# A change to a kernel

A Trainium2 kernel in Tile. Each change is traced through the code before it is run; then its result is given, and at the end why.

## The kernel

This version passes the check below. Parts that the changes do not touch are left out, as marked.

~~~python
from contextlib import ExitStack
import concourse.bass as bass
import concourse.tile as tile
from concourse import mybir
from concourse.masks import make_identity
from concourse._compat import with_exitstack
F32 = mybir.dt.float32
BF16 = mybir.dt.bfloat16
I32 = mybir.dt.int32
AF = mybir.ActivationFunctionType
ALU = mybir.AluOpType
AX = mybir.AxisListType
AFTER = mybir.DependencyInfo(mybir.DependencyClass.Sync, mybir.DependencyReason.DATA)
P = 128
# ... lines 15 to 18 left out
def kernel_body(
    ctx: ExitStack,
    tc: tile.TileContext,
    x: bass.AP,
    a_wq: bass.AP,
    a_wk: bass.AP,
    a_wv: bass.AP,
    a_wo: bass.AP,
    g1: bass.AP,
    g2: bass.AP,
    w_down: bass.AP,
    f_wq: bass.AP,
    f_wk: bass.AP,
    f_wv: bass.AP,
    w_up: bass.AP,
    router_w: bass.AP,
    w1: bass.AP,
    w2: bass.AP,
    w3: bass.AP,
    rope_a: bass.AP,
    rope_f: bass.AP,
    out: bass.AP,
):
    nc = tc.nc
    B, T, D = x.shape
    NT = T // P
    L = w_down.shape[1]
# ... lines 46 to 48 left out
    E, _, F = w1.shape
    FC = F // P
    GB = B // 2
    GT = GB * NT
    const = ctx.enter_context(tc.tile_pool(name="const", bufs=1))
    keep = ctx.enter_context(tc.tile_pool(name="keep", bufs=1))
    work = ctx.enter_context(tc.tile_pool(name="work", bufs=2))
    deep = ctx.enter_context(tc.tile_pool(name="deep", bufs=4))
    stat = ctx.enter_context(tc.tile_pool(name="stat", bufs=2))
    dram = ctx.enter_context(tc.tile_pool(name="dram", bufs=1, space=bass.MemoryType.DRAM))
    ps2 = ctx.enter_context(tc.tile_pool(name="ps2", bufs=3, space=bass.MemoryType.PSUM))
    ps1 = ctx.enter_context(tc.tile_pool(name="ps1", bufs=1, space=bass.MemoryType.PSUM))
    po1 = ctx.enter_context(tc.tile_pool(name="po1", bufs=1, space=bass.MemoryType.PSUM))
    def wide(name):
        return ps2.tile([P, 2, 512], F32, tag="wide", name=name)
    def bank(name):
        return ps1.tile([P, 512], F32, tag="bank", name=name)
    x_all = keep.tile([P, B * NT, D], F32, name="x_all")
    for b in range(B):
# ... lines 68 to 71 left out
    wqk = const.tile([P, 2, 2, D], F32, name="wqk")
    for i, w in enumerate((a_wq, a_wk)):
        nc.scalar.dma_start(out=wqk[:, i, 0, :], in_=w[0])
        nc.scalar.dma_start(out=wqk[:, i, 1, 0 : D // 2], in_=w[0][:, D // 2 : D])
        nc.scalar.dma_start(out=wqk[:, i, 1, D // 2 : D], in_=w[0][:, 0 : D // 2])
    ropea = const.tile([P, 2, T], F32, name="ropea")
    nc.scalar.dma_start(out=ropea, in_=rope_a)
    wv = const.tile([P, D], F32, name="wv")
    nc.scalar.dma_start(out=wv, in_=a_wv[0])
    wo = const.tile([P, D], F32, name="wo")
    nc.scalar.dma_start(out=wo, in_=a_wo[0])
    wdown = const.tile([P, L], F32, name="wdown")
    nc.gpsimd.dma_start(out=wdown, in_=w_down)
    wqkv = const.tile([L, 3, L], F32, name="wqkv")
    for i, w in enumerate((f_wq, f_wk, f_wv)):
        nc.gpsimd.dma_start(out=wqkv[:, i, :], in_=w)
    wup = const.tile([L, D], F32, name="wup")
    nc.gpsimd.dma_start(out=wup, in_=w_up)
    wr = const.tile([P, E], F32, name="wr")
    nc.gpsimd.dma_start(out=wr, in_=router_w)
    g1c = const.tile([P, 1], F32, name="g1c")
    nc.gpsimd.dma_start(out=g1c, in_=g1.rearrange("(p o) -> p o", o=1))
    g2c = const.tile([P, 1], F32, name="g2c")
    nc.gpsimd.dma_start(out=g2c, in_=g2.rearrange("(p o) -> p o", o=1))
    ropef = const.tile([P, NT, 2, HD], F32, name="ropef")
    nc.gpsimd.dma_start(out=ropef, in_=rope_f.rearrange("(t p) s d -> p t s d", p=P))
    w13s = const.tile([P, E, 2, F], F32, name="w13s")
    w2s = const.tile([P, E, FC, D], F32, name="w2s")
    for s in range(2):
        es = slice(s * E // 2, (s + 1) * E // 2)
        nc.sync.dma_start(out=w13s[:, es, 0, :], in_=w1[es].rearrange("e d f -> d e f"))
        nc.sync.dma_start(out=w13s[:, es, 1, :], in_=w3[es].rearrange("e d f -> d e f"))
        nc.sync.dma_start(
            out=w2s[:, es, :, :], in_=w2[es].rearrange("e (c f) d -> f e c d", f=P)
        )
    ident = const.tile([P, P], F32, name="ident")
    make_identity(nc, ident)
    ident_bf = const.tile([P, P], BF16, name="ident_bf")
    nc.vector.tensor_copy(ident_bf, ident)
    def causal(name, dtype, fill, queries_on_partitions):
        m = const.tile([P, P], dtype, name=name)
        nc.gpsimd.memset(m, 0.0)
        sign = 1 if queries_on_partitions else -1
        nc.gpsimd.affine_select(
# ... lines 116 to 119 left out
            base=0,
            pattern=[[-sign, P]],
            channel_multiplier=sign,
# ... lines 123 to 127 left out
    order = const.tile([P, E], F32, name="order")
    for e in range(E):
        nc.gpsimd.memset(order[:, e : e + 1], float(E - e))
    earlier = const.tile([P, P], BF16, name="earlier")
    nc.gpsimd.memset(earlier, 1.0)
    nc.gpsimd.affine_select(
        out=earlier,
        in_=earlier,
        compare_op=ALU.is_gt,
        fill=0.0,
        base=0,
        pattern=[[1, P]],
        channel_multiplier=-1,
    )
    every = const.tile([P, P], BF16, name="every")
    nc.gpsimd.memset(every, 1.0)
    upto = const.tile([P, E, E], F32, name="upto")
    nc.gpsimd.memset(upto, 1.0)
    nc.gpsimd.affine_select(
        out=upto,
        in_=upto,
        compare_op=ALU.is_ge,
        fill=0.0,
        base=0,
# ... lines 152 to 158 stand in the diff
    nc.vector.tensor_copy(count, count_i)
    rows_to = const.tile([P, MOST], F32, name="rows_to")
    nc.vector.tensor_scalar(rows_to, count, float(P), None, ALU.mult)
    def ring(name, n, width, dtype, ones):
        pads = []
        for i in range(n):
            pad = keep.tile([P, NT, 4, width], dtype, name=f"{name}{i}")
            nc.gpsimd.memset(pad, 0.0)
            if ones(i) is not None:
                nc.gpsimd.memset(pad[:, :, :, ones(i)], 1.0)
            pads.append(pad)
        return pads
    qpads = ring("qpad", 3, HR, BF16, lambda i: None)
# ... lines 172 to 201 stand in the diff
        nc.vector.reciprocal(dst, sd)
    def ln_stats(src, n0, tag, n=GT):
        st = stat.tile([P, n, 6], F32, tag="bnst", name=f"bnst_{tag}_{n0}")
        mv = stat.tile([P, n, 2], F32, tag=f"mv_{tag}", name=f"mv_{tag}_{n0}")
        for i in range(n):
            nc.vector.bn_stats(st[:, i, :], src[:, n0 + i, :])
        for i in range(n):
            nc.vector.bn_aggr(mv[:, i, :], st[:, i, :])
        ve = stat.tile([P, n], F32, tag="ve", name=f"ve_{tag}_{n0}")
        nc.vector.tensor_scalar(ve, mv[:, :, 1], EPS, None, ALU.add)
        rstd = stat.tile([P, n], F32, tag=f"rstd_{tag}", name=f"rstd_{tag}_{n0}")
        root(rstd, ve)
        return mv, rstd
    def ln_apply(dst, src, st, i):
        mv, rstd = st
        nc.vector.tensor_scalar(
            dst, src, mv[:, i, 0:1], rstd[:, i : i + 1], ALU.subtract, ALU.mult
        )
    def rms_stats(src, n0, tag, n=GT):
        ss = stat.tile([P, n], F32, tag="ss", name=f"ss_{tag}_{n0}")
        for i in range(n):
            sq = work.tile([P, D], F32, tag="sq", name=f"sq_{tag}_{n0}_{i}", bufs=1)
            nc.scalar.activation(
                sq, src[:, n0 + i, :], AF.Square, accum_out=ss[:, i : i + 1]
            )
        ve = stat.tile([P, n], F32, tag="ve", name=f"vr_{tag}_{n0}")
        nc.vector.tensor_scalar(ve, ss, 1.0 / D, EPS, ALU.mult, ALU.add)
        rs = stat.tile([P, n], F32, tag=f"rms_{tag}", name=f"rms_{tag}_{n0}")
        root(rs, ve)
        return rs
    def transposed(src, name, rows=P):
        ps = bank(name)
        for t in range(NT):
            nc.tensor.transpose(ps[:rows, t * P : (t + 1) * P], src[:, t, :], ident)
        return ps
    def attn_front(b, st):
        xn = work.tile([P, NT, D], F32, tag="xn", name=f"xn_{b}")
        for t in range(NT):
            ln_apply(xn[:, t, :], x_all[:, b * NT + t, :], st, (b % GB) * NT + t)
        ps = transposed(xn, f"xnT_ps_{b}")
        xnT = work.tile([P, T], F32, tag="xnT", name=f"xnT_{b}")
        nc.scalar.copy(xnT, ps)
        roped = []
        for i in range(2):
            pq = wide(f"pq_{b}_{i}")
            for s in range(2):
                nc.tensor.matmul(pq[:, s, :], wqk[:, i, s, :], xnT, start=True, stop=True)
            two = deep.tile([P, 2, T], F32, tag="pk", name=f"two_{b}_{i}", bufs=5)
            nc.vector.tensor_tensor(two, pq, ropea, ALU.mult)
            r = work.tile([P, T], F32, tag=f"roped{i}", name=f"roped_{b}_{i}")
            nc.gpsimd.tensor_tensor(r, two[:, 0, :], two[:, 1, :], ALU.add)
            roped.append(r)
        pv = bank(f"pv_{b}")
        for t in range(NT):
            nc.tensor.matmul(
                pv[:, t * P : (t + 1) * P], xnT[:, t * P : (t + 1) * P], wv, start=True, stop=True
            )
        v = work.tile([P, NT, D], F32, tag="v", name=f"v_{b}")
        nc.scalar.copy(v, pv.rearrange("p (t d) -> p t d", d=D))
        return roped[0], roped[1], v
    def attn_back(b, q, k, v):
        probs = []
        sums = work.tile([P, NT], F32, tag="sums", name=f"sums_{b}")
        for half in range(NT // 2):
            sc = wide(f"sc_{b}_{half}")
            for i in range(2):
# ... lines 268 to 272 left out
                nc.tensor.matmul(sc[:, i, t * P : n], ident, mask_a, start=False, stop=True)
            for i in range(2):
                t = 2 * half + i
                n = (t + 1) * P
                nmax = deep.tile([P, 1], F32, tag="nmax", name=f"nmax_{b}_{t}")
                nc.vector.tensor_reduce(nmax, sc[:, i, :n], AX.X, ALU.max, negate=True)
                p = deep.tile([P, T], F32, tag="p", name=f"p_{b}_{t}")
# ... lines 280 to 282 left out
                probs.append(p)
        pT = work.tile([P, NT, T], F32, tag="pT", name=f"pT_{b}", bufs=1)
        for t in range(NT):
            ps = bank(f"pT_ps_{b}_{t}")
            for j in range(t + 1):
                nc.tensor.transpose(
                    ps[:, j * P : (j + 1) * P], probs[t][:, j * P : (j + 1) * P], ident
                )
            nc.vector.tensor_copy(
                pT[:, 0 : t + 1, t * P : (t + 1) * P],
                ps.rearrange("p (j c) -> p j c", c=P)[:, 0 : t + 1, :],
            )
        po = bank(f"po_{b}")
        for j in range(NT):
            nc.tensor.matmul(
                po[:, j * P :], v[:, j, :], pT[:, j, j * P :], start=(j == 0), stop=(j == NT - 1)
            )
        oT = work.tile([P, T], F32, tag="oT", name=f"oT_{b}")
        nc.scalar.copy(oT, po)
        rinv = work.tile([P, NT], F32, tag="rinv", name=f"rinv_{b}")
        nc.vector.reciprocal(rinv, sums)
        pr = bank(f"pr_{b}")
        for t in range(NT):
            nc.tensor.matmul(
                pr[:, t * P : (t + 1) * P], oT[:, t * P : (t + 1) * P], wo, start=True, stop=True
            )
        nc.vector.tensor_tensor(
            h_all[:, b * NT : (b + 1) * NT, :],
            pr.rearrange("p (t d) -> p t d", d=D),
            rinv.unsqueeze(2).to_broadcast([P, NT, D]),
            ALU.mult,
        )
    def between(gr):
        n0 = gr * GT
        st = ln_stats(h_all, n0, "r")
        for i in range(GT):
            ln_apply(h_all[:, n0 + i, :], h_all[:, n0 + i, :], st, i)
        for b in range(GB):
            n = slice(n0 + b * NT, n0 + (b + 1) * NT)
            nc.gpsimd.tensor_tensor(x_all[:, n, :], x_all[:, n, :], h_all[:, n, :], ALU.add)
        st = ln_stats(x_all, n0, "h")
        for i in range(GT):
            ln_apply(h_all[:, n0 + i, :], x_all[:, n0 + i, :], st, i)
        return rms_stats(h_all, n0, "h")
    def split(thirds, x, shape, tag, name, bufs):
        a, b, c = thirds
        nc.gpsimd.tensor_copy(a, x)
        r = work.tile(shape, F32, tag=tag, name=name, bufs=bufs)
        nc.gpsimd.tensor_tensor(r, x, a, ALU.subtract)
        yield
# ... lines 333 to 335 left out
    def ffn_front(b, rs):
        hs = work.tile([P, NT, D], F32, tag="xn", name=f"hs_{b}")
        for t in range(NT):
            i = (b % GB) * NT + t
            nc.vector.tensor_scalar(
                hs[:, t, :], h_all[:, b * NT + t, :], rs[:, i : i + 1], None, ALU.mult
            )
        yield
        ps = transposed(hs, f"hT_ps_{b}")
        hT = work.tile([P, T], F32, tag="xnT", name=f"hT_{b}")
        nc.scalar.activation(hT, ps, AF.Copy, scale=g1c)
        yield
        pc = bank(f"pc_{b}")
        nc.tensor.matmul(pc[:L, :], wdown, hT, start=True, stop=True)
        cT = work.tile([L, T], F32, tag="cT", name=f"cT_{b}")
# ... lines 351 to 397 left out
    class Unit:
# ... lines 399 to 404 left out
        def rows(self, pad, first, step):
# ... lines 406 to 412 left out
        def queries(self):
            self.qpad = qpads[self.n % len(qpads)]
            self.rows(self.qpad, 0, 0)
        def keys(self):
            self.kpad = kpads[self.n % len(kpads)]
            self.rows(self.kpad, H, HD)
# ... lines 419 to 423 left out
        def turned(self, pad, tag, engine, bufs):
            ps = ps1.tile([P, 2, T], BF16, tag="bank", name=f"{tag}_{self.name}_ps")
            for pair in range(2):
                for t in range(NT):
                    nc.tensor.transpose(
                        ps[:, pair, t * P : (t + 1) * P],
# ... lines 430 to 432 left out
            sb = deep.tile([P, 2, T], BF16, tag=tag, name=f"{tag}_{self.name}", bufs=bufs)
            if engine is nc.scalar:
                nc.scalar.copy(sb, ps)
            else:
                nc.vector.tensor_copy(sb, ps)
# ... lines 438 to 445 left out
        def rowwise(self, t, pairs):
            n = (t + 1) * P
            sc = self.sc[t, pairs] = wide(f"sm_{self.name}_{t}_{pairs[0]}")
            for c, pair in enumerate(pairs):
                for i in range(2):
                    at = slice(i * HR, i * HR + S9)
                    nc.tensor.matmul(
                        sc[:, i, c * n : (c + 1) * n],
                        self.qT[at, pair, t * P : n],
                        self.kT[at, pair, :n],
# ... lines 456 to 458 left out
        def highest(self, t, pairs):
            n, w = (t + 1) * P, len(pairs)
            sc = self.sc.pop((t, pairs))
            for i in range(2):
                nc.tensor.matmul(
                    sc[:, i, : w * n].rearrange("p (c n) -> p c n", n=n)[:, :, t * P : n],
                    ident_bf,
                    mask_q.unsqueeze(1).to_broadcast([P, w, P]),
# ... lines 467 to 469 left out
            nc.vector.tensor_reduce(
                self.nm[:, t, :].rearrange("p (c i) -> p i c", i=2)[:, :, pairs[0] : pairs[0] + w],
                sc[:, :, : w * n].rearrange("p i (c n) -> p i c n", n=n),
                AX.X,
# ... lines 474 to 486 left out
        def columnwise(self, parts):
            sc = self.sc[parts] = wide(f"sT_{self.name}_{parts[0][0]}_{parts[0][1]}")
            c = 0
            for j, pair in parts:
                n = T - j * P
                for i in range(2):
                    at = slice(i * HR, i * HR + S9 + 3)
                    nc.tensor.matmul(
                        sc[:, i, c : c + n],
                        self.kT[at, pair, j * P : (j + 1) * P],
                        self.mT[at, pair, j * P :],
# ... lines 498 to 501 left out
        def weights(self, parts):
            sc = self.sc.pop(parts)
            p = deep.tile(
                [P, 2, T], F32, tag="pk", name=f"pk_{self.name}_{parts[0][0]}_{parts[0][1]}", bufs=5
            )
            c = 0
            for j, pair in parts:
                last, c = c, c + T - j * P
                self.p[j, pair] = p[:, :, last:c]
            blocks = sc[:, :, : last + P].rearrange("p i (c n) -> p i c n", n=P)
            for i in range(2):
                nc.tensor.matmul(
                    blocks[:, i, :: max(last // P, 1), :],
                    ident_bf,
                    mask_k.unsqueeze(1).to_broadcast([P, len(parts), P]),
# ... lines 517 to 519 left out
            nc.scalar.activation(p[:, :, :c], sc[:, :, :c], AF.Exp, scale=HD**-0.5)
        def weigh(self, j):
            if (self.g, j) == (0, 0):
                made[self.b] += (po1.tile([P, T], F32, tag="po", name=f"po_{self.b}"),)
# ... lines 524 to 532 left out
    def ffn_back(b):
        po = made.pop(b)[2]
        oT = work.tile([P, T], F32, tag="oT", name=f"foT_{b}")
        nc.scalar.copy(oT, po)
        yield
        pn = bank(f"pn_{b}")
        for t in range(NT):
            nc.tensor.transpose(pn[:, t * P : (t + 1) * P], oT[:, t * P : (t + 1) * P], ident)
# ... lines 541 to 543 left out
        o_nat = work.tile([P, NT, L], F32, tag="o_nat", name=f"o_nat_{b}", bufs=1)
        nc.vector.tensor_tensor(
            o_nat.rearrange("p t (h d) -> p (t h) d", d=HD),
            pn8[:, :, 0:HD],
            rinv.unsqueeze(2).to_broadcast([P, NT * H, HD]),
            ALU.mult,
        )
        yield
        yield
        ps = transposed(o_nat, f"onT_ps_{b}", rows=L)
        onT = work.tile([L, T], F32, tag="cT", name=f"onT_{b}")
        nc.scalar.copy(onT, ps[:L, :])
        yield
        pu = bank(f"pu_{b}")
        for t in range(NT):
            nc.tensor.matmul(
                pu[:, t * P : (t + 1) * P], onT[:, t * P : (t + 1) * P], wup, start=True, stop=True
            )
        n = slice(b * NT, (b + 1) * NT)
# ... lines 563 to 605 stand in the diff
        probs = tmp("probs")
        nc.scalar.activation(probs, logits, AF.Exp)
        yield
        total = one("total")
        red(total, probs, AX.X, ALU.add)
        rtotal = one("rtotal")
        nc.vector.reciprocal(rtotal, total)
        tt(probs, probs, spread(rtotal), ALU.mult)
        def first_of_largest(src, c):
            m = one(f"m{c}")
            red(m, src, AX.X, ALU.max)
            eq = tmp("eq")
            tt(eq, src, spread(m), ALU.is_equal)
# ... lines 619 to 735 stand in the diff
            w = len(pairs[s])
            ph = wide(f"ph_{g.name}_{s}")
            for i, k in enumerate(pairs[s]):
                nc.tensor.matmul(
                    ph[:, i, :],
                    xTs[s][:, i * P : (i + 1) * P],
                    w13s[:, bass.ds(ids[k], 1), :, :].rearrange("p e s f -> p (e s f)"),
                    start=True,
                    stop=True,
                )
            sil = deep.tile([P, 2, F], F32, tag="p", name=f"sil_{g.name}_{s}")
            nc.scalar.activation(sil[:, :w, :], ph[:, :w, :F], AF.Silu)
            hids[s] = deep.tile([P, 2, F], F32, tag="p", name=f"hid_{g.name}_{s}")
            nc.vector.tensor_tensor(hids[s][:, :w, :], sil[:, :w, :], ph[:, :w, F:], ALU.mult)
        def turn_hidden(s):
            w = len(pairs[s])
            ps = wide(f"hT_ps_{g.name}_{s}").rearrange("p a (c n) -> p a c n", n=P)[:, 0:1, :, :]
            ps = ps.rearrange("p a c n -> p (a c) n")
            for i in range(w):
                for c in range(FC):
                    nc.tensor.transpose(
                        ps[:, i * FC + c, :], hids[s][:, i, c * P : (c + 1) * P], ident
                    )
# ... lines 759 to 765 stand in the diff
                    nc.tensor.matmul(
                        py[:, i * P : (i + 1) * P],
                        hTs[s][:, i * FC + c, :],
                        w2s[:, bass.ds(ids[k], 1), c, :].rearrange("p e d -> p (e d)"),
# ... lines 770 to 780 stand in the diff
        for s in range(-2, n + 1):
            if s % 2 == 0:
                load((s + 2) // 2 + 2) if s >= -2 else None
            for stage, at in ((turn, s + 2), (hidden, s + 1), (turn_hidden, s), (answers, s - 1)):
# ... lines 785 to 875 stand in the diff
    sts = [ln_stats(x_all, 0, "x")]
    roots = []
    front = attn_front(0, sts[0])
    sts.append(ln_stats(x_all, GT, "x"))
    for b in range(B):
        after = attn_front(b + 1, sts[(b + 1) // GB]) if b + 1 < B else None
        attn_back(b, *front)
        front = after
        if b == GB:
            roots.append(between(0))
    for _ in ffn_front(0, roots[0]):
        pass
    roots.append(between(1))
    side, later = [], []
    def step(tasks):
        while tasks:
            try:
                return next(tasks[0])
            except StopIteration:
                tasks.pop(0)
    def aside():
        step(side)
        step(later)
    N = B * NG
    units = [Unit(n) for n in range(N)]
    def period(n):
        def of(i):
            return units[i] if 0 <= i < N else None
        before, u, v, w = of(n - 1), of(n), of(n + 1), of(n + 2)
        A, C, AC = (0,), (1,), (0, 1)
        if u and u.g == 2 and u.b + 2 < B:
            side.append(ffn_front(u.b + 2, roots[(u.b + 2) // GB]))
# ... lines 908 to 913 left out
        if before:
            before.weigh(1)
            before.weigh(3)
# ... lines 917 to 921 left out
        if before:
            before.weigh(2)
            if before.g == NG - 1:
                side.insert(0, ffn_back(before.b))
        aside()
        if v:
            v.rowwise(2, A)
        if u:
            u.columnwise(((0, 0),))
            u.weights(((0, 0),))
        if v:
            v.highest(2, A)
        if w:
            w.keys()
        aside()
        if v:
            v.rowwise(2, C)
        if u:
            u.columnwise(((0, 1),))
            u.weights(((0, 1),))
        if v:
# ... lines 943 to 948 stand in the diff
            u.columnwise(((1, 0), (3, 0)))
            u.weights(((1, 0), (3, 0)))
        if v:
            v.highest(1, AC)
        aside()
        if v:
            v.rowwise(0, AC)
        if u:
            u.columnwise(((1, 1), (3, 1)))
            u.weights(((1, 1), (3, 1)))
        if v:
            v.highest(0, AC)
# ... lines 961 to 966 stand in the diff
            u.weigh(0)
        aside()
    with tc.manual_schedule():
        side.append(ffn_front(1, roots[0]))
        for w in units[:1]:
            w.values()
            w.queries()
            w.keys()
            w.turn_q()
            w.turn_k()
        for n in range(-1, N + 1):
# ... lines 978 to 993 stand in the diff
    "L0_attn_x",
    "L0_attn_wq",
    "L0_attn_wk",
    "L0_attn_wv",
    "L0_attn_wo",
    "L0_ffn_g1",
    "L0_ffn_g2",
    "L0_ffn_w_down",
    "L0_ffn_wq",
    "L0_ffn_wk",
    "L0_ffn_wv",
    "L0_ffn_w_up",
    "L0_ffn_router_w",
    "L0_ffn_w1",
    "L0_ffn_w2",
    "L0_ffn_w3",
]
_OUTS = [((8, 512, 128), "float32")]
def _tables(length, width, head):
# ... lines 1013 to 1019 left out
    mult = f(width ** (-0.5))
    rope_a = np.stack([np.concatenate([cos, cos]), np.concatenate([-sin, sin])], axis=1) * mult
    inv = (f(1.0) / np.power(f(10000.0), np.arange(0, head, 2, dtype=f) / f(head))).astype(f)
    ang = (pos[:, None] * inv[None, :]).astype(f)
    cos, sin = np.repeat(np.cos(ang), 2, axis=1), np.repeat(np.sin(ang), 2, axis=1)
    sin[:, 0::2] *= -1
    rope_f = np.stack([cos, sin], axis=1)
    return np.ascontiguousarray(rope_a, dtype=f), np.ascontiguousarray(rope_f, dtype=f)
def kernel(**inputs):
# ... lines 1029 to 1031 left out
    from concourse import mybir as _mybir
    from concourse.bass_utils import run_bass_kernel_spmd as _run
    nc = _bacc.Bacc("TRN2", target_bir_lowering=False, num_devices=1)
    arrays, args = {}, []
    _, length, width = inputs["L0_attn_x"].shape
    rope_a, rope_f = _tables(length, width, inputs["L0_ffn_wq"].shape[0] // 16)
    given = [(name, inputs[name]) for name in _INS] + [("rope_a", rope_a), ("rope_f", rope_f)]
    for name, value in given:
        a = _np.ascontiguousarray(value)
        arrays[f"in_{name}_dram"] = a
        args.append(nc.dram_tensor(f"in_{name}_dram", a.shape, _mybir.dt.from_np(a.dtype), kind="ExternalInput").ap())
    for i, (shape, dtype) in enumerate(_OUTS):
        dt = _mybir.dt.from_np(_np.dtype(dtype))
        args.append(nc.dram_tensor(f"out_{i}_dram", shape, dt, kind="ExternalOutput").ap())
# ... lines 1046 to 1048 left out
    got = tuple(r.results[0][f"out_{i}_dram"] for i in range(len(_OUTS)))
    return got[0]
~~~

## The check

Each version is built for the chip and then run in the instruction-level simulator with its race detector on. The run must end, and the outputs must be finite and agree with the reference within bounds. A version can fail by a data race, a semaphore race, a deadlock, NaN or inf, wrong values, a read of memory that it has not written, or a refusal by the build. The simulator fills memory that was never written with NaN and refuses most reads of bytes that still belong to an earlier tile. Tile gives a tile its slot at its first write; tiles of one tag take their slots in the order in which the code first writes them, while other ready work may be reordered; a deadlock over slots is found when the kernel is built.

## Change 1, to the kernel above

~~~diff
--- before.py
+++ after.py
@@ -152,7 +152,7 @@
         pattern=[[1, E], [-1, E]],
         channel_multiplier=0,
     )
-    MOST = 2 * GT + E
+    MOST = 2 * B * NT
     count_i = const.tile([P, MOST], I32, name="count_i")
     nc.gpsimd.iota(count_i, pattern=[[1, MOST]], base=0, channel_multiplier=0)
     count = const.tile([P, MOST], F32, name="count")
@@ -172,30 +172,45 @@
     kpads = ring("kpad", 2, HR, BF16, lambda i: slice(S9, S9 + 3))
     vpads = ring("vpad", NG, HP, F32, lambda i: slice(i * 2 * HD + HD, i * 2 * HD + HD + 1))
     h_all = keep.tile([P, B * NT, D], F32, name="h_all")
-    pos_all = keep.tile([P, B * NT, 2], I32, name="pos_all")
-    gate_all = keep.tile([P, B * NT, 2], F32, name="gate_all")
+    DR = D + 2
     class Group:
         def __init__(self, batches):
             self.batches = batches
             self.name = str(batches[0])
             self.n0, self.n = batches[0] * NT, len(batches) * NT
-            self.tiles = (2 * self.n * P + E * (P - 1)) // P
-            self.xs = dram.tile([self.tiles * P, D], F32, name=f"xs_{self.name}")
-            self.ys = dram.tile([self.tiles * P, D], F32, name=f"ys_{self.name}")
+            n = self.n
+            self.tiles = (2 * n * P + E * (P - 1)) // P
+            self.xs = dram.tile([self.tiles * P, DR], F32, name=f"xs_{self.name}")
+            self.ys = dram.tile([(2 * n + 1) * P, D], F32, name=f"ys_{self.name}")
             self.ids = keep.tile([P, self.tiles], I32, name=f"ids_{self.name}")
-            self.sent = []
-    groups = [Group(range(0, GB)), Group(range(GB, B - 1))]
-    none = const.tile([P, D], F32, name="none")
-    nc.gpsimd.memset(none, 0.0)
-    for g in groups:
-        for k in range(0, g.tiles, 4):
-            m = min(4, g.tiles - k)
-            nc.sync.dma_start(
-                out=g.xs[k * P : (k + m) * P].rearrange("(m p) d -> p m d", p=P),
-                in_=none.unsqueeze(1).to_broadcast([P, m, D]),
-            )
-    tT_last = keep.tile([P, T], F32, name="tT_last")
-    gate_last = keep.tile([P, NT, E], F32, name="gate_last")
+            self.back = keep.tile([P, 2 * n + 1], I32, name=f"back_{self.name}")
+            nc.gpsimd.iota(self.back, pattern=[[P, 2 * n + 1]], base=0, channel_multiplier=1)
+            self.chosen = keep.tile([P, n + 1, E], BF16, name=f"chosen_{self.name}")
+            nc.vector.memset(self.chosen[:, n, :], 0.0)
+            self.ones = keep.tile([P, 2, n, E], BF16, name=f"ones_{self.name}")
+            self.gates = keep.tile([P, 2, n], F32, name=f"gates_{self.name}")
+            self.rms = keep.tile([P, n], F32, name=f"rms_{self.name}")
+            none = const.tile([P, DR], F32, name=f"none_{self.name}")
+            nc.vector.memset(none[:, : D + 1], 0.0)
+            nc.vector.tensor_copy(none[:, D + 1 :].bitcast(I32), self.back[:, 2 * n :])
+            for k in range(0, self.tiles, 4):
+                m = min(4, self.tiles - k)
+                nc.sync.dma_start(
+                    out=self.xs[k * P : (k + m) * P].rearrange("(m p) d -> p m d", p=P),
+                    in_=none.unsqueeze(1).to_broadcast([P, m, DR]),
+                )
+            self.sent, self.answered = [], []
+    groups = [Group(range(0, B - 2)), Group(range(B - 2, B))]
+    of_batch = {b: g for g in groups for b in g.batches}
+    spacer = const.tile([P, 1], F32, name="spacer")
+    def alone(ins, key, seen):
+        tc.declare_no_dep(ins, group=key, reason="rows of their own")
+        tc.add_to_no_dep_group(key, ins)
+        seen.append(ins)
+        nc.gpsimd.memset(spacer, 0.0)
+    def behind_all(ins, seen):
+        for other in seen:
+            tc.add_manual_dep(ins, other.name, AFTER, reason="rows of every transfer")
     def root(dst, src):
         sd = stat.tile([P, src.shape[1]], F32, tag="sd", name="sd")
         nc.scalar.activation(sd, src, AF.Sqrt)
@@ -563,43 +578,38 @@
         nc.vector.tensor_tensor(
             h_all[:, n, :], h_all[:, n, :], pu.rearrange("p (t d) -> p t d", d=D), ALU.add
         )
-        for g in groups:
-            if b == g.batches[-1]:
-                later.append(route(g.batches, g))
-    def route(batches, group):
-        n0, n = batches[0] * NT, len(batches) * NT
-        rs = rms_stats(h_all, n0, "t", n)
-        yield
-        def normed(dst, i):
-            nc.vector.tensor_scalar(dst, h_all[:, n0 + i, :], rs[:, i : i + 1], None, ALU.mult)
-        logits = work.tile([P, n, E], F32, tag="logits", name=f"logits_{n0}")
-        for b in batches:
-            i0 = b * NT - n0
-            ts = work.tile([P, NT, D], F32, tag="xn", name=f"ts_{b}")
-            for t in range(NT):
-                normed(ts[:, t, :], i0 + t)
-            yield
-            ps = transposed(ts, f"tT_ps_{b}")
-            tT = work.tile([P, T], F32, tag="xnT", name=f"tT_{b}") if group else tT_last
-            nc.scalar.activation(tT, ps, AF.Copy, scale=g2c)
-            yield
-            pl = bank(f"pl_{b}")
-            for t in range(NT):
-                nc.tensor.matmul(
-                    pl[:, t * E : (t + 1) * E], tT[:, t * P : (t + 1) * P], wr, start=True, stop=True
-                )
-            nc.vector.tensor_copy(
-                logits[:, i0 : i0 + NT, :], pl[:, : NT * E].rearrange("p (t e) -> p t e", e=E)
-            )
-            yield
+        later.append(route(b))
+    tt, red = nc.vector.tensor_tensor, nc.vector.tensor_reduce
+    def normed(dst, n, rs, i):
+        nc.vector.tensor_scalar(dst, h_all[:, n, :], rs[:, i : i + 1], None, ALU.mult)
+    def route(b):
+        g = of_batch[b]
+        n0, i0 = b * NT, b * NT - g.n0
+        at = slice(i0, i0 + NT)
+        rs = rms_stats(h_all, n0, "t", NT)
+        ts = work.tile([P, NT, D], F32, tag="xn", name=f"ts_{b}")
+        for t in range(NT):
+            normed(ts[:, t, :], n0 + t, rs, t)
+        yield
+        nc.vector.tensor_copy(g.rms[:, at], rs)
+        ps = transposed(ts, f"tT_ps_{b}")
+        tT = work.tile([P, T], F32, tag="xnT", name=f"tT_{b}")
+        nc.scalar.activation(tT, ps, AF.Copy, scale=g2c)
+        yield
+        pl = bank(f"pl_{b}")
+        for t in range(NT):
+            nc.tensor.matmul(
+                pl[:, t * E : (t + 1) * E], tT[:, t * P : (t + 1) * P], wr, start=True, stop=True
+            )
         def tmp(tag):
-            return work.tile([P, n, E], F32, tag=tag, name=f"{tag}_{n0}", bufs=1)
+            return work.tile([P, NT, E], F32, tag=tag, name=f"{tag}_{b}", bufs=1)
         def one(tag):
-            return work.tile([P, n], F32, tag=tag, name=f"{tag}_{n0}", bufs=1)
+            return work.tile([P, NT], F32, tag=tag, name=f"{tag}_{b}", bufs=1)
         def spread(a):
-            return a.unsqueeze(2).to_broadcast([P, n, E])
-        orders = order.unsqueeze(1).to_broadcast([P, n, E])
-        tt, red = nc.vector.tensor_tensor, nc.vector.tensor_reduce
+            return a.unsqueeze(2).to_broadcast([P, NT, E])
+        orders = order.unsqueeze(1).to_broadcast([P, NT, E])
+        logits = tmp("logits")
+        nc.vector.tensor_copy(logits, pl[:, : NT * E].rearrange("p (t e) -> p t e", e=E))
         top = one("top")
         red(top, logits, AX.X, ALU.max)
         tt(logits, logits, spread(top), ALU.subtract)
@@ -619,117 +629,116 @@
             tt(eq, eq, orders, ALU.mult)
             f = one("f")
             red(f, eq, AX.X, ALU.max)
-            oh = tmp(f"oh{c}")
-            tt(oh, eq, spread(f), ALU.is_equal)
-            return m, oh
-        yield
-        m1, oh1 = first_of_largest(probs, 1)
+            tt(g.ones[:, c, at, :], eq, spread(f), ALU.is_equal)
+            return m
+        m1 = first_of_largest(probs, 0)
         yield
         rest = tmp("rest")
-        nc.vector.scalar_tensor_tensor(rest, oh1, -2.0, probs, ALU.mult, ALU.add)
-        m2, oh2 = first_of_largest(rest, 2)
-        yield
+        nc.vector.scalar_tensor_tensor(rest, g.ones[:, 0, at, :], -2.0, probs, ALU.mult, ALU.add)
+        m2 = first_of_largest(rest, 1)
         both = one("both")
         tt(both, m1, m2, ALU.add)
         rm = one("rm")
         nc.vector.reciprocal(rm, both)
-        if not group:
-            tt(oh1, oh1, oh2, ALU.add)
-            tt(oh1, oh1, probs, ALU.mult)
-            tt(gate_last, oh1, spread(rm), ALU.mult)
-            return
         for c, m in enumerate((m1, m2)):
-            tt(gate_all[:, n0 : n0 + n, c], m, rm, ALU.mult)
-        chosen = work.tile([P, n + 1, E], BF16, tag="chosen", name=f"chosen_{n0}", bufs=1)
-        tt(chosen[:, :n, :], oh1, oh2, ALU.add)
-        nc.vector.memset(chosen[:, n, :], 0.0)
-        yield
-        pc = bank(f"before_{n0}")[:, : (n + 1) * E].rearrange("p (i e) -> p i e", e=E)
-        nc.tensor.matmul(pc, earlier, chosen, start=True, stop=False)
+            tt(g.gates[:, c, at], m, rm, ALU.mult)
+        tt(g.chosen[:, at, :], g.ones[:, 0, at, :], g.ones[:, 1, at, :], ALU.add)
+        yield
+        if b == g.batches[-1]:
+            yield from sort(g)
+    def sort(g):
+        n, k = g.n, g.tiles
+        pc = bank(f"before_{g.name}")[:, : (n + 1) * E].rearrange("p (i e) -> p i e", e=E)
+        nc.tensor.matmul(pc, earlier, g.chosen, start=True, stop=False)
         for i in range(n):
             nc.tensor.matmul(
                 pc[:, i + 1 :, :],
                 every,
-                chosen[:, i, :].unsqueeze(1).to_broadcast([P, n - i, E]),
+                g.chosen[:, i, :].unsqueeze(1).to_broadcast([P, n - i, E]),
                 start=False,
                 stop=(i == n - 1),
             )
-        before = work.tile([P, n + 1, E], F32, tag="before", name=f"placed_{n0}", bufs=1)
+        before = work.tile([P, n + 1, E], F32, tag="before", name=f"placed_{g.name}", bufs=1)
         nc.vector.tensor_copy(before, pc)
         full = before[:, n, :]
         yield
-        cmp = work.tile([P, E, n], F32, tag="cmp", name=f"cmp_{n0}", bufs=1)
+        cmp = work.tile([P, E, n], F32, tag="cmp", name=f"cmp_{g.name}", bufs=1)
         tt(
             cmp,
             full.unsqueeze(2).to_broadcast([P, E, n]),
             rows_to[:, :n].unsqueeze(1).to_broadcast([P, E, n]),
             ALU.is_gt,
         )
-        tiles = stat.tile([P, E], F32, tag="tiles", name=f"tiles_{n0}", bufs=1)
+        tiles = stat.tile([P, E], F32, tag="tiles", name=f"tiles_{g.name}", bufs=1)
         red(tiles, cmp, AX.X, ALU.add)
-        part = work.tile([P, E, E], F32, tag="part", name=f"part_{n0}", bufs=1)
+        part = work.tile([P, E, E], F32, tag="part", name=f"part_{g.name}", bufs=1)
         tt(part, upto, tiles.unsqueeze(1).to_broadcast([P, E, E]), ALU.mult)
-        ends = stat.tile([P, E], F32, tag="ends", name=f"ends_{n0}", bufs=1)
+        ends = stat.tile([P, E], F32, tag="ends", name=f"ends_{g.name}", bufs=1)
         red(ends, part, AX.X, ALU.add)
-        first = stat.tile([P, E], F32, tag="first", name=f"first_{n0}", bufs=1)
+        first = stat.tile([P, E], F32, tag="first", name=f"first_{g.name}", bufs=1)
         tt(first, ends, tiles, ALU.subtract)
         nc.vector.tensor_scalar(first, first, float(P), None, ALU.mult)
-        place = tmp("place")
-        tt(place, before[:, :n, :], first.unsqueeze(1).to_broadcast([P, n, E]), ALU.add)
-        yield
-        row = work.tile([P, 2, n], F32, tag="row", name=f"row_{n0}", bufs=1)
-        for c, oh in enumerate((oh1, oh2)):
-            tt(oh, oh, place, ALU.mult)
-            red(row[:, c, :], oh, AX.X, ALU.add)
-        k = group.tiles
-        past = work.tile([P, k, E - 1], F32, tag="past", name=f"past_{n0}", bufs=1)
+        place = before[:, :n, :]
+        tt(place, place, first.unsqueeze(1).to_broadcast([P, n, E]), ALU.add)
+        yield
+        row = work.tile([P, 2, n], F32, tag="row", name=f"row_{g.name}", bufs=1)
+        at = work.tile([P, n, E], F32, tag="cmp", name=f"at_{g.name}", bufs=1)
+        for c in range(2):
+            tt(at, g.ones[:, c], place, ALU.mult)
+            red(row[:, c, :], at, AX.X, ALU.add)
+        rows = work.tile([P, 2, n], I32, tag="rows", name=f"rows_{g.name}", bufs=1)
+        nc.vector.tensor_copy(rows, row)
+        yield
+        past = work.tile([P, k, E - 1], F32, tag="past", name=f"past_{g.name}", bufs=1)
         tt(
             past,
             ends[:, : E - 1].unsqueeze(1).to_broadcast([P, k, E - 1]),
             count[:, :k].unsqueeze(2).to_broadcast([P, k, E - 1]),
             ALU.is_le,
         )
-        idf = work.tile([P, k], F32, tag="idf", name=f"idf_{n0}", bufs=1)
+        idf = work.tile([P, k], F32, tag="idf", name=f"idf_{g.name}", bufs=1)
         red(idf, past, AX.X, ALU.add)
-        nc.vector.tensor_copy(group.ids, idf)
-        yield
+        nc.vector.tensor_copy(g.ids, idf)
         for i in range(n):
-            ts = work.tile([P, D], F32, tag="tsent", name=f"tsent_{n0 + i}", bufs=3)
-            normed(ts, i)
+            yield
+            ts = work.tile([P, 2, DR], F32, tag="tsent", name=f"tsent_{g.n0 + i}", bufs=3)
             for c in range(2):
-                at = pos_all[:, n0 + i, c : c + 1]
-                nc.gpsimd.tensor_copy(at, row[:, c, i : i + 1])
+                normed(ts[:, c, :D], g.n0 + i, g.rms, i)
+            nc.vector.tensor_copy(ts[:, :, D], g.gates[:, :, i])
+            nc.vector.tensor_copy(ts[:, :, D + 1].bitcast(I32), g.back[:, i : 2 * n : n])
+            for c in range(2):
                 sent = nc.gpsimd.indirect_dma_start(
-                    out=group.xs,
-                    out_offset=bass.IndirectOffsetOnAxis(ap=at, axis=0),
-                    in_=ts,
+                    out=g.xs,
+                    out_offset=bass.IndirectOffsetOnAxis(ap=rows[:, c, i : i + 1], axis=0),
+                    in_=ts[:, c, :],
                     in_offset=None,
                 )
-                tc.declare_no_dep(sent.ins, group=group.name, reason="rows of their own")
-                tc.add_to_no_dep_group(group.name, sent.ins)
-                group.sent.append(sent.ins)
-            yield
+                alone(sent.ins, f"xs{g.name}", g.sent)
     def sorted_experts(g):
         assert len(g.sent) == 2 * g.n
         pairs = [range(k, min(k + 2, g.tiles)) for k in range(0, g.tiles, 2)]
-        xks, xTs, hids, hTs, ids = {}, {}, {}, {}, {}
+        xks, xTs, hids, hTs, ids, tails = {}, {}, {}, {}, {}, {}
         def load(c):
             k, m = 4 * c, min(4, g.tiles - 4 * c)
             if m > 0:
-                xks[c] = work.tile([P, 4, D], F32, tag="xk", name=f"xk_{g.name}_{c}", bufs=3)
+                xks[c] = work.tile([P, 4, DR], F32, tag="xk", name=f"xk_{g.name}_{c}", bufs=3)
                 got = nc.sync.dma_start(
                     out=xks[c][:, :m, :],
                     in_=g.xs[k * P : (k + m) * P].rearrange("(m p) d -> p m d", p=P),
                 )
-                for sent in g.sent:
-                    tc.add_manual_dep(got.ins, sent.name, AFTER, reason="rows of every transfer")
+                behind_all(got.ins, g.sent)
         def turn(s):
             w = len(pairs[s])
             ps = bank(f"xT_ps_{g.name}_{s}")
             for i, k in enumerate(pairs[s]):
-                nc.tensor.transpose(ps[:, i * P : (i + 1) * P], xks[k // 4][:, k % 4, :], ident)
+                nc.tensor.transpose(ps[:, i * P : (i + 1) * P], xks[k // 4][:, k % 4, :D], ident)
             xTs[s] = work.tile([P, T], F32, tag="xnT", name=f"xkT_{g.name}_{s}")
             nc.scalar.activation(xTs[s][:, : w * P], ps[:, : w * P], AF.Copy, scale=g2c)
+            k0 = pairs[s][0]
+            tails[s] = work.tile([P, 2, 2], F32, tag="tail", name=f"tail_{g.name}_{s}", bufs=6)
+            nc.gpsimd.tensor_copy(
+                tails[s][:, :w, :], xks[k0 // 4][:, k0 % 4 : k0 % 4 + w, D:]
+            )
             for k in pairs[s]:
                 ids[k] = nc.tensor.value_load(g.ids[0:1, k : k + 1], min_val=0, max_val=E - 1)
         def hidden(s):
@@ -759,7 +768,6 @@
             hTs[s] = work.tile([P, 2 * FC, P], F32, tag="roped0", name=f"hT_{g.name}_{s}")
             nc.vector.tensor_copy(hTs[s][:, : w * FC, :], ps[:, : w * FC, :])
         def answers(s):
-            w, k0 = len(pairs[s]), pairs[s][0]
             py = po1.tile([P, T], F32, tag="po", name=f"py_{g.name}_{s}")
             for i, k in enumerate(pairs[s]):
                 for c in range(FC):
@@ -770,11 +778,20 @@
                         start=(c == 0),
                         stop=(c == FC - 1),
                     )
-            y = work.tile([P, 2, D], F32, tag="oT", name=f"y_{g.name}_{s}")
-            nc.scalar.copy(y[:, :w, :], py[:, : w * P].rearrange("p (i d) -> p i d", d=D))
-            nc.sync.dma_start(
-                out=g.ys[k0 * P : (k0 + w) * P].rearrange("(i p) d -> p i d", p=P), in_=y[:, :w, :]
-            )
+            for i, k in enumerate(pairs[s]):
+                y = work.tile([P, D], F32, tag="answer", name=f"answer_{g.name}_{k}", bufs=4)
+                nc.scalar.activation(
+                    y, py[:, i * P : (i + 1) * P], AF.Copy, scale=tails[s][:, i, 0:1]
+                )
+                sent = nc.gpsimd.indirect_dma_start(
+                    out=g.ys,
+                    out_offset=bass.IndirectOffsetOnAxis(
+                        ap=tails[s][:, i, 1:2].bitcast(I32), axis=0
+                    ),
+                    in_=y,
+                    in_offset=None,
+                )
+                alone(sent.ins, f"ys{g.name}", g.answered)
         n = len(pairs)
         load(0)
         load(1)
@@ -785,91 +802,27 @@
                 if 0 <= at < n:
                     stage(at)
             yield
-    def gathered(g):
-        got = {}
-        def gather(i):
+    def finish(g):
+        for b in g.batches:
+            i = b * NT - g.n0
+            got = work.tile([P, 2, NT, D], F32, tag="pT", name=f"got_{b}", bufs=1)
             for c in range(2):
-                got[i, c] = work.tile([P, D], F32, tag="got", name=f"got_{g.n0 + i}_{c}", bufs=8)
-                nc.gpsimd.indirect_dma_start(
-                    out=got[i, c],
-                    out_offset=None,
-                    in_=g.ys,
-                    in_offset=bass.IndirectOffsetOnAxis(
-                        ap=pos_all[:, g.n0 + i, c : c + 1], axis=0
-                    ),
-                )
-        for i in range(g.n + 3):
-            if i < g.n:
-                gather(i)
-            if i >= 3:
-                n = g.n0 + i - 3
-                for c in range(2):
-                    nc.vector.scalar_tensor_tensor(
-                        h_all[:, n, :],
-                        got[i - 3, c],
-                        gate_all[:, n, c : c + 1],
-                        h_all[:, n, :],
-                        ALU.mult,
-                        ALU.add,
-                    )
+                r = (c * g.n + i) * P
+                ins = nc.sync.dma_start(
+                    out=got[:, c], in_=g.ys[r : r + T].rearrange("(t p) d -> p t d", p=P)
+                )
+                behind_all(ins.ins, g.answered)
             yield
-        yield from finish(g.batches)
-    def all_experts(b):
-        def hidden(e):
-            hid = deep.tile([P, FC, T], F32, tag="pk", name=f"hid_{b}_{e}", bufs=5)
-            for c in range(FC):
-                ph = wide(f"ph_{b}_{e}_{c}")
-                for i in range(2):
-                    nc.tensor.matmul(
-                        ph[:, i, :],
-                        w13s[:, e, i, c * P : (c + 1) * P],
-                        tT_last,
-                        start=True,
-                        stop=True,
-                    )
-                sil = deep.tile([P, T], F32, tag="p", name=f"sil_{b}_{e}_{c}")
-                nc.scalar.activation(sil, ph[:, 0, :], AF.Silu)
-                nc.vector.tensor_tensor(hid[:, c, :], sil, ph[:, 1, :], ALU.mult)
-            return hid
-        def collect(e, hid):
-            py = bank(f"py_{b}_{e}")
-            for t in range(NT):
-                for c in range(FC):
-                    nc.tensor.matmul(
-                        py[:, t * P : (t + 1) * P],
-                        hid[:, c, t * P : (t + 1) * P],
-                        w2s[:, e, c, :],
-                        start=(c == 0),
-                        stop=(c == FC - 1),
-                    )
-            for t in range(NT):
-                n = b * NT + t
-                nc.vector.scalar_tensor_tensor(
-                    h_all[:, n, :],
-                    py[:, t * P : (t + 1) * P],
-                    gate_last[:, t, e : e + 1],
-                    h_all[:, n, :],
-                    ALU.mult,
-                    ALU.add,
-                )
-        pending = None
-        for e in range(E):
-            hid = hidden(e)
+            at = slice(b * NT, (b + 1) * NT)
+            for c in range(2):
+                tt(h_all[:, at, :], h_all[:, at, :], got[:, c], ALU.add)
             yield
-            if pending is not None:
-                collect(*pending)
-                yield
-            pending = (e, hid)
-        collect(*pending)
-        yield from finish([b])
-    def finish(batches):
-        n0, n = batches[0] * NT, len(batches) * NT
-        st = ln_stats(h_all, n0, "o", n)
-        yield
-        for b in batches:
+        st = ln_stats(h_all, g.n0, "o", g.n)
+        yield
+        for b in g.batches:
             y = work.tile([P, NT, D], F32, tag="xn", name=f"y_{b}")
             for t in range(NT):
-                ln_apply(y[:, t, :], h_all[:, b * NT + t, :], st, b * NT + t - n0)
+                ln_apply(y[:, t, :], h_all[:, b * NT + t, :], st, b * NT + t - g.n0)
             nc.gpsimd.tensor_tensor(y, y, x_all[:, b * NT : (b + 1) * NT, :], ALU.add)
             nc.sync.dma_start(out=out[b].rearrange("(t p) d -> p t d", p=P), in_=y)
             yield
@@ -943,6 +896,7 @@
             v.highest(2, C)
         if w:
             w.turn_q()
+        step(later)
         if v:
             v.rowwise(1, AC)
         if u:
@@ -961,6 +915,7 @@
             v.lower()
         if w:
             w.turn_k()
+        step(later)
         if u:
             u.columnwise(((2, 0), (2, 1)))
             u.weights(((2, 0), (2, 1)))
@@ -978,16 +933,11 @@
             period(n)
         while side:
             step(side)
-        later.append(route([B - 1], None))
         for g in groups:
             for _ in sorted_experts(g):
-                aside()
-                aside()
-            later.append(gathered(g))
-        for _ in all_experts(B - 1):
-            aside()
-            aside()
-            aside()
+                step(later)
+                step(later)
+            later.append(finish(g))
         while later:
             step(later)
 _INS = [
~~~

### Trace

1. Hunks in order.
- `MOST` goes from `2 * GT + E` to `2 * B * NT`, which changes `count_i`, `count` and `rows_to`.
- `Group` now holds six and two batches. It adds `back`, `chosen`, `ones`, `gates`, `rms` and a per-group `none`. `xs` rows are `D + 2` wide and `ys` has `(2 * n + 1) * P` rows. `alone`, `behind_all` and `spacer` are new.
- `route` works per batch, and `sort` runs after a group's last batch. Scatters carry the gate and return row.
- `sorted_experts` adds `tails` (tag "tail", 6 buffers) and `answer` (4 buffers), and scatters answers into `ys`.
- `gathered` and `all_experts` go. `finish` reads `ys` into a tile of tag "pT".
- `period` gains two `step(later)` calls, and the final driver changes.

2. Table sizes. B=8 and NT=4 give n=24 and n=8. E is not printed as a number; with E=8, group 0 has (6144+1016)//128 = 55 tiles and group 1 has (2048+1016)//128 = 23. `count[:, :k]` needs 55 columns and has 64. `rows_to[:, :n]` needs 24. An expert receives at most one row per token, so at most 24 full tiles, and comparing with 0..23 times 128 covers it. The PSUM tile `before_` uses 25·8 = 200 columns of 512. These close.

3. Return rows. `iota(self.back, pattern=[[P, 2 * n + 1]], channel_multiplier=1)` gives back[p,j] = 128j+p. For i=0, n=24, `g.back[:, i : 2 * n : n]` selects columns 0 and 24. For i=23 it selects 23 and 47. `finish` reads from `r = (c * g.n + i) * P`, so choice 1 of batch 5 starts at (24+20)·128, matching columns 44..47. Every row below 2n·128 is written once. Column 48 is the padding destination, ending at row 6271 of 6272, in bounds.

4. Can a row of `xs` be read before it is written? `none[:, : D + 1]` is zeroed, and column D+1 takes `back[:, 2n]`. The fill covers all 55 tiles (last trip k=52, m=3). Scatters replace real rows. Padding keeps x=0, gate=0 and a valid integer. No NaN enters, since Silu(0)·0 and the later product stay 0.

5. Does the index survive copying? Vector copies between int32 views are exact below 2^24. The later `nc.gpsimd.tensor_copy(tails...)` copies it as fp32, a subnormal bit pattern. Source and destination have one dtype and no arithmetic is asked. The Trainium skill does not say that this engine flushes such a value. A flush would send rows to row 0 and give wrong values. This remains a small risk. The transpose uses `:D`, so the tail never reaches TensorE.

6. `tails` and `xk` lifetimes. At loop value s, turn(s+2) writes a tail and answers(s-1) reads one, so four are live against 6. load(3) occurs at s=0 and reuses xk_0, whose readers turn(0) and turn(1), including the new tail copies, ran at s=-2 and s=-1. `k0 % 4` is 0 or 2, so the w=2 slice stays inside four. The last trip has one tile, k=54, in xk_13 with m=3, at position 2, loaded. These close.

7. Is "xnT" (pool default 2) overcommitted? ffn_back(7) is inserted in period 32 with four `aside()` calls left, while its printed yields need a fifth step before `later.append(route(b))`. Thus route(7) begins during group 0's experts. After turn(0) writes xTs[0], two later-steps write ts_7 and then tT_7. At s=-1, turn(1) wants a third xnT tile before hidden(0), the reader that frees xTs[0], appears in the code.

8. Does that close a cycle? The blocked instruction is ScalarE's write of xTs[1]. TensorE runs the transposes into "bank", then hidden(0)'s matmuls into "wide". Those need xTs[0], ids[0], ids[1] and a wide slot, none produced by the blocked write. Once they finish, xTs[0]'s slot is free and ScalarE proceeds. tT_7 and xTs[0] were already written. No engine cycle exists, provided the builder lets ready TensorE work pass the blocked write. How `manual_schedule` treats this is not visible, so a deadlock stays possible but not shown.

9. "xn": a side task and a later task hold at most one each, against two. "roped0" has hTs[s] and hTs[s-1], two. "cmp" is reused by `at_` after `red(tiles, cmp...)`. "pT" is 8 KiB and `got` only 4 KiB. The removed eight `got` buffers free 4 KiB and `tT_last` 2 KiB, against additions of similar size, so no large growth follows.

10. Does `assert len(g.sent) == 2 * g.n` hold? route(5) has 5+3+24 = 32 yielding steps. It is queued near period 25, and periods 25..32 show at least six later-steps each, about 48. route(6) needs 5 more, total 37. For group 1, route(7) needs 16 plus an end, against 62 calls during group 0 (31 yields, two steps each). Both asserts hold.

11. Ordering on `xs`. Real destinations from `sort` are distinct, so the no-dep group is truthful there. `behind_all(got.ins, g.sent)` makes each load wait for every scatter with a Sync edge. This matters because the Trainium skill's DMA page says two DMAs on one queue are not ordered and only the completion semaphore is.

12. Ordering on `ys`. Real rows are distinct and `behind_all(ins.ins, g.answered)` holds each read behind all 55 or 23 answers. Padding rows differ: any two tiles with padding on partition p both write row 2n·128+p. Within one DMA indices differ by partition, so the unique-index rule holds. Across DMAs the same bytes may be written concurrently, and `alone` removes the edge between them. `spacer` orders Pool instructions, not transfer completion.

13. Consequence of step 12. All such writes carry zero, and `finish` stops at row 2n·128, so no result depends on their order. A detector comparing actual rows would report it. One honoring the declared group would not. The printed code does not settle which applies; the `xs` scatters pass under the same declaration but are disjoint.

14. Numerics. Scaling the answer by its gate on ScalarE and adding both choices equals the earlier gated sum up to rounding. `ones` in bf16 holds exact 0 and 1, and row numbers below 7040 are exact in fp32. The last batch now uses the sorted path, with the same mathematics.

15. Weighing. Values, shapes and real-row ordering close. The riskiest new access is the answer scatter: its read is closed by `behind_all(ins.ins, g.answered)`, while its padding overlap is undone only by the declaration and by nobody reading those rows. That race ranks first among possible faults, then the xnT slot order. The forecast is a narrow pass.

Verdict before the run: it passes the check (chance of passing: 57 in 100).

### Result

The version failed with a data race.

~~~text
RaceCondition: Single-core race (core 0)
WRITE(ys_0_198) without proper synchronization with prior op WRITE(ys_0_198) that updates DMASW5_49 to 256, but this WRITE only waited on DMASW5_49 >= 240. Both are SDMA packets (numbered per (queue, engine) ring, over the whole run, in the order their producers registered them): prior is packet #125 on SWDGE queue 0 (qPoolDynamic) engine 2; current is packet #126 on SWDGE queue 0 (qPoolDynamic) engine 2: same ring (engine 2), but no packet from #125 up to (not including) #126 carries DMB or WB, and a bit on the later packet itself orders nothing before it. Remedy: DMB or WB on the earlier pac [cut]
Prior Instruction I-9076 :  PL DMACopy wait:S[Activation_49]>=525 out=[dt.float32@ys_0_198_set:[[128, 6272], [1, 128]]] in=[dt.float32@answer_0_52_9072_set:[[128, 128], [1, 128]], dt.int32@tail_0_26_8935_set+1:[[4, 128], [1, 1]], R[Pool_last_index_9074]] queue=qPoolDynamic mode=Copy oob_is_err=True cce_op=AluOpType.bypass single_packet=False ant_dge_precooked=False  update:S[DMASW5_49]+=16
Current Instruction I-9082 :  PL DMACopy wait:S[Activation_49]>=526 out=[dt.float32@ys_0_198_set:[[128, 6272], [1, 128]]] in=[dt.float32@answer_0_53_9078_set:[[128, 128], [1, 128]], dt.int32@tail_0_26_8935_set+3:[[4, 128], [1, 1]], R[Pool_last_index_9080]] queue=qPoolDynamic mode=Copy oob_is_err=True cce_op=AluOpType.bypass single_packet=False ant_dge_precooked=False  update:S[DMASW6_49]+=16
  F
~~~

## Trying a fix

Steps 12 and 13 found it: `answer_0_52` (I-9076) and `answer_0_53` (I-9082), both likely holding padding, scatter into row `2n·128+p` of `ys_0_198`; the later waits only for DMASW5_49 >= 240, not 256. Each tile needs padding rows of its own, so that `alone` declares the truth.

~~~diff
--- before.py
+++ after.py
@@ -182,8 +182,9 @@
             self.tiles = (2 * n * P + E * (P - 1)) // P
             self.xs = dram.tile([self.tiles * P, DR], F32, name=f"xs_{self.name}")
-            self.ys = dram.tile([(2 * n + 1) * P, D], F32, name=f"ys_{self.name}")
+            slots = 2 * n + self.tiles
+            self.ys = dram.tile([slots * P, D], F32, name=f"ys_{self.name}")
             self.ids = keep.tile([P, self.tiles], I32, name=f"ids_{self.name}")
-            self.back = keep.tile([P, 2 * n + 1], I32, name=f"back_{self.name}")
-            nc.gpsimd.iota(self.back, pattern=[[P, 2 * n + 1]], base=0, channel_multiplier=1)
+            self.back = keep.tile([P, slots], I32, name=f"back_{self.name}")
+            nc.gpsimd.iota(self.back, pattern=[[P, slots]], base=0, channel_multiplier=1)
             self.chosen = keep.tile([P, n + 1, E], BF16, name=f"chosen_{self.name}")
             nc.vector.memset(self.chosen[:, n, :], 0.0)
@@ -193,5 +194,5 @@
             none = const.tile([P, DR], F32, name=f"none_{self.name}")
             nc.vector.memset(none[:, : D + 1], 0.0)
-            nc.vector.tensor_copy(none[:, D + 1 :].bitcast(I32), self.back[:, 2 * n :])
+            nc.vector.tensor_copy(none[:, D + 1 :].bitcast(I32), self.back[:, slots - 1 :])
             for k in range(0, self.tiles, 4):
                 m = min(4, self.tiles - k)
@@ -740,4 +741,6 @@
                 tails[s][:, :w, :], xks[k0 // 4][:, k0 % 4 : k0 % 4 + w, D:]
             )
+            dest = tails[s][:, :w, 1].bitcast(I32)
+            tt(dest, dest, g.back[:, 2 * g.n + k0 : 2 * g.n + k0 + w], ALU.min)
             for k in pairs[s]:
                 ids[k] = nc.tensor.value_load(g.ids[0:1, k : k + 1], min_val=0, max_val=E - 1)
~~~

The minimum leaves real rows, all below 2n·128, and turns the padding value into `(2n + k)·128 + p`, one row per tile k and partition. No two answer scatters of a group then share a row. With E=8 `back` grows to 103 and 39 columns, about 300 bytes a partition; values below 13184 are exact. Risks: the int32 minimum on a bitcast view, a build refusal, or a fault in group 1 or `finish` that the first race hid. Chance of passing: 80 in 100.

The patched version passed the check.

The run confirms that with padding rows of its own for each tile the check finds no race; the patched version was not run on a chip. The patch cures the fault: it separates destinations, adds no wait between the answer scatters and undoes no part of the change. It gives up some memory, for the longer `back` and `ys`, and adds one Vector minimum per `turn`. No hunk was tested alone.

## Why change 1 failed

The deciding rule is the check's: within one ring a later write is not ordered after an earlier write. The Trainium skill's DMA page agrees that only a completion semaphore orders two DMAs. Before the change `ys` took plain writes to separate blocks, so the padding rows of each tile had places of their own, and no row was shared.

By the code, a chip's results would be unharmed: the colliding plain writes carry zeros, and `finish` never reads those rows (not run).

The trace in hindsight. Step 12 found the cause: tiles with padding on one partition "both write row 2n·128+p" and `alone` removes the edge. Step 13 left open whether the detector honours the declared group, and step 15 turned that into a pass. The assumption was that `tc.declare_no_dep` might also excuse an actual overlap. The declared reason, "rows of their own", was false for the `ys` padding. Removing an edge creates no order, and neither equal values nor unread rows order two writes.

Step 12 also said nothing about the four `answer` buffers. They make tile k+4 wait for tile k, which limits the exposed pairs to tiles fewer than four apart.

The slot cycle left possible in step 8 and the integer copied as fp32 in step 5 both stand in the patched version, which takes its minimum after that copy. Its run met neither, but the subnormal copy was not run on a chip. The counts of 55 tiles, 6272 rows and 31 yields with two steps each recount correctly.

To carry over. When scatters are declared independent because their rows are distinct, check the padding rows as well as the real ones: a shared dump row written by several DMAs in flight is an unordered write-write overlap, even if all write zero and nobody reads it.
